# A change to a kernel

A Trainium2 kernel in Tile for eight cores. Each change is traced through the code before it is run; then its result is given, and at the end why.

## The inputs

From the reference program:

~~~python
kernel_name = 'mk_cond_resid_d1_seqx_r2_324d77'
_drawn_inputs = setup_float32
def setup_float32(seed: int=0):
    np.random.seed(seed)
    _w = jnp.asarray
    def _rec_inputs():
        import jax
        import jax.numpy as jnp
        _rk = jax.random.key(0)
        x = 7.22e-05 + 1 * jax.random.normal(jax.random.fold_in(_rk, 1), (16, 512, 1024), jnp.float32)
        _lenS = 512 - jax.random.randint(jax.random.fold_in(_rk, 7), (16,), 0, max(1, 512 // 4) + 1, jnp.int32)
        _lenS2 = 512 - jax.random.randint(jax.random.fold_in(_rk, 8), (16,), 0, max(1, 512 // 4) + 1, jnp.int32)
        cond_2048 = jax.random.bernoulli(jax.random.fold_in(_rk, 11), 0.5063, (16, 1024)).astype(jnp.float32)
        return (x, cond_2048)
    x, cond_2048 = _rec_inputs()
    def _L0_cond_setup():
        import jax, jax.numpy as jnp
        import numpy as np
        NH = 8
        NEG = -1e+30
        key = jax.random.key(0)
        k1, k2, k3, k4 = jax.random.split(key, 4)
        B, D, T = (4, 512, 1024)
        x = jax.random.normal(k1, (B, D, T), dtype=jnp.float32)
        mask = jax.random.randint(k2, (B, T), 0, 2).astype(jnp.float32)
        lim = float(np.sqrt(6.0 / (D + D)))
        Wq = jax.random.uniform(k3, (D, D), dtype=jnp.float32, minval=-lim, maxval=lim)
        Wo = jax.random.uniform(k4, (D, D), dtype=jnp.float32, minval=-lim, maxval=lim)
        return {'x': x, 'mask': mask, 'Wq': Wq, 'Wo': Wo}
    _L0_cond_all = _L0_cond_setup()
    _L0_cond_in = {k: v for k, v in _L0_cond_all.items() if k in ('Wq', 'Wo')}
    del _L0_cond_all
    return {'x': x, 'cond_2048': cond_2048, 'L0_cond_Wq': _L0_cond_in['Wq'], 'L0_cond_Wo': _L0_cond_in['Wo']}
def setup_float32(seed=0):
    import zlib
    import numpy as np
    out = dict(_drawn_inputs(seed))
    spreads = {}
    factors = {}
    for name, (base, spread) in spreads.items():
        noise = np.random.default_rng([zlib.crc32(name.encode()), seed]).standard_normal(out[name].shape)
        drawn = base * np.exp(spread * noise) if base else spread * noise
        out[name] = jnp.asarray(drawn.astype(out[name].dtype))
    for name, factor in factors.items():
        out[name] = (out[name] * factor).astype(out[name].dtype)
    return out
def setup_inputs():
    return {k: jnp.asarray(v).astype(jnp.bfloat16) for k, v in setup_float32(0).items()}
~~~

## The kernel

This version passes the check below.

~~~python
import numpy as np
from concourse import mybir
from concourse.libnrt import get_dma_mask_from_physical, logical_to_physical_core_id
BF = mybir.dt.bfloat16
F16 = mybir.dt.float16
F32 = mybir.dt.float32
I32 = mybir.dt.int32
U16 = mybir.dt.uint16
U32 = mybir.dt.uint32
AF = mybir.ActivationFunctionType
ALU = mybir.AluOpType
AX = mybir.AxisListType
ET = mybir.EngineType
NB = 2
H = 8
DK = 64
D = 512
T = 1024
NS = 576
NSG = 641
MCOL = NSG
UCOL = 0
SCALE = 0.125
QC = [[(0, 192), (192, 192), (384, 192)]] * 2
TC = [[(0, 304), (304, 352), (656, 368)]] * 2
TG = [[306, 354, 372]] * 2
NSW = 128
def input_shard_spec():
    return {
        "x": (("core_a", "core_b", "hbm"), None, None),
        "cond_2048": (("core_a", "core_b", "hbm"), None),
    }
def _consts():
    p = np.arange(128)
    cols = {}
    parts = []
    at = 0
    def put(name, a):
        nonlocal at
        a = np.asarray(a, dtype=np.float32)
        cols[name] = (at, at + a.shape[1])
        parts.append(a)
        at += a.shape[1]
    put("ident", np.eye(128))
    put("upper", (p[:, None] < p[None, :]))
    put("half", np.stack([np.broadcast_to(((p % 16) // 8 == h)[None, :], (128, 128)) for h in range(2)], 1).reshape(128, 256))
    put("sel", np.stack([(p[:, None] == 2 * np.arange(64)[None, :] + h) for h in range(2)], 1).reshape(128, 128))
    put("iota16", np.broadcast_to(np.arange(16)[None], (128, 16)))
    ic = np.concatenate([np.arange(36), np.arange(32, 36), [0]])
    put("iotac", np.broadcast_to(ic[None], (128, 41)))
    put("tval", p[:, None] * 8 + np.arange(8)[None])
    put("slot", np.stack([p, 128 + p, 256 + p, 384 + p, 512 + p % 64], 1))
    return np.concatenate(parts, 1).astype(np.float16), cols
def kernel(tc, ins, outs):
    nc = tc.nc
    out = outs[0]
    x_in, m_in, wq_in, wo_in = ins["x"], ins["cond_2048"], ins["L0_cond_Wq"], ins["L0_cond_Wo"]
    carr, cc_cols = _consts()
    ctab = nc.inline_tensor(carr)
    from contextlib import ExitStack
    es = ExitStack()
    with es:
        recvp = es.enter_context(tc.sbuf_pool(name="recv", bufs=1))
        cp = es.enter_context(tc.sbuf_pool(name="const", bufs=1))
        wp = es.enter_context(tc.sbuf_pool(name="work", bufs=1))
        xp = es.enter_context(tc.sbuf_pool(name="xi", bufs=5))
        bp = es.enter_context(tc.sbuf_pool(name="batch", bufs=2))
        pp = es.enter_context(tc.sbuf_pool(name="probs", bufs=4))
        ps_s = es.enter_context(tc.psum_pool(name="ps_s", bufs=2))
        ps_v = es.enter_context(tc.psum_pool(name="ps_v", bufs=2))
        ps_m = es.enter_context(tc.psum_pool(name="ps_m", bufs=2))
        NCH = NB * 6
        recv = [recvp.tile([128, 7, 2 * TC[k // 6][k // 2 % 3][1]], BF, name=f"recv{k}") for k in range(NCH - 4)]
        for k, old in ((8, 2), (9, 3), (10, 4), (11, 5)):
            recv.append(recv[old][:, :, 0:2 * TC[1][k // 2 % 3][1]])
        mk = cp.tile([128, NB, 8], BF, name="mk")
        ct = cp.tile([128, carr.shape[1]], F16, name="ct")
        xs = [wp.tile([128, 4, T], BF, name=f"x{b}") for b in range(NB)]
        wq = xp.tile([128, 4, D], BF, name="wq", tag="xi")
        wo = xp.tile([128, 4, D], BF, name="wo", tag="xi")
        with tc.manual_schedule(engines={ET.SP}):
            nc.sync.dma_start(out=mk[:], in_=m_in.rearrange("b (p j) -> p b j", j=8))
            nc.sync.dma_start(out=ct[:], in_=ctab[:, :])
            for pr in range(2):
                nc.sync.dma_start(out=xs[0][:, 2 * pr:2 * pr + 2], in_=x_in[0, 256 * pr:256 * (pr + 1), :].rearrange("(a p) t -> p a t", p=128))
                nc.sync.dma_start(out=wq[:, :, 256 * pr:256 * pr + 256], in_=wq_in.rearrange("(a p) i -> p a i", p=128)[:, :, 256 * pr:256 * pr + 256])
            for pr in range(2):
                nc.sync.dma_start(out=xs[1][:, 2 * pr:2 * pr + 2], in_=x_in[1, 256 * pr:256 * (pr + 1), :].rearrange("(a p) t -> p a t", p=128))
            nc.sync.dma_start(out=wo[:], in_=wo_in.rearrange("(a p) i -> p a i", p=128))
        def cst(name, lo=0, hi=None):
            a, b = cc_cols[name]
            return ct[:, a + lo:(b if hi is None else a + hi)]
        junk = cp.tile([128, 128], BF, name="junk")
        nc.vector.memset(junk[:].bitcast(U32), 0)
        one8 = cp.tile([128, 8], F32, name="one8")
        nc.vector.memset(one8[:], 1.0)
        onem = cp.tile([128, 128], F16, name="onem")
        nc.vector.memset(onem[:], 1.0)
        ident = cp.tile([128, 128], BF, name="ident")
        wqT = cp.tile([128, 4, D], BF, name="wqT")
        woT = cp.tile([128, 4, D], BF, name="woT")
        V = [wp.tile([128, 5, 4, 130], BF, name=f"V{b}") for b in range(NB)]
        qT = [wp.tile([128, 4, NS], BF, name=f"qT{b}") for b in range(NB)]
        oc = [wp.tile([128, 2, NS + 1, 2], BF, name=f"oc{b}") for b in range(NB)]
        def clear_pads(b):
            nc.gpsimd.memset(V[b][:, 4].rearrange("p a b -> p (a b)").bitcast(U32), 0)
        def warm(n):
            for _ in range(n):
                wt = ps_v.tile([128, 512], F32, name="wt", tag="pv")
                nc.tensor.matmul(wt[:], lhsT=junk[:, 0:128], rhs=junk[:].unsqueeze(1).to_broadcast([128, 4, 128]), start=True, stop=True)
        cs = cp.tile([128, NB, 8], F16, name="cs")
        rowtot = cp.tile([128, NB], F16, name="rowtot")
        offs = cp.tile([128, 2, NB], F32, name="offs")
        vi = cp.tile([128, NB, 8], I32, name="vi")
        ab = cp.tile([128, 2, NB, 8], I32, name="ab")
        abf = cp.tile([128, 2, NB, 8], F16, name="abf")
        tm = cp.tile([128, NB, 8], F16, name="tm")
        gidx = [cp.tile([128, 41], U16, name=f"gidx{b}") for b in range(NB)]
        uidx = [[cp.tile([128, -(-TG[b][c] // 16)], U16, name=f"uidx{b}_{c}") for c in range(3)] for b in range(NB)]
        valid = cp.tile([128, NB, 5], F32, name="valid")
        vm = cp.tile([128, NB, 8], F16, name="vm")
        def number_slots():
            for b in range(NB):
                nc.vector.tensor_tensor_scan(out=cs[:, b], data0=one8[:], data1=mk[:, b], initial=0.0, op0=ALU.mult, op1=ALU.add)
            nc.vector.tensor_copy(out=rowtot[:], in_=cs[:, :, 7])
            off = ps_m.tile([128, 2, NB], F32, name="off", tag="m")
            nc.tensor.matmul(off[:, 0], lhsT=cst("upper"), rhs=rowtot[:], start=True, stop=True)
            nc.tensor.matmul(off[:, 1], lhsT=onem[:], rhs=rowtot[:], start=True, stop=True)
            nc.vector.tensor_tensor(out=tm[:], in0=mk[:], in1=cst("tval").unsqueeze(1).to_broadcast([128, NB, 8]), op=ALU.mult)
            nc.vector.tensor_copy(out=ident[:], in_=cst("ident"))
            nc.vector.tensor_copy(out=offs[:], in_=off[:])
            nc.vector.scalar_tensor_tensor(out=vi[:], in0=cs[:], scalar=-1.0, in1=offs[:, 0].unsqueeze(2).to_broadcast([128, NB, 8]), op0=ALU.add, op1=ALU.add)
            nc.vector.tensor_scalar(out=ab[:, 0], in0=vi[:], scalar1=4, scalar2=None, op0=ALU.arith_shift_right)
            nc.vector.tensor_scalar(out=ab[:, 1], in0=vi[:], scalar1=15, scalar2=None, op0=ALU.bitwise_and)
            nc.vector.tensor_copy(out=abf[:], in_=ab[:])
        bmr = [cp.tile([128, 8, 8, 16], F16, name=f"bmr{b}") for b in range(NB)]
        am = [cp.tile([128, 8, 41], F16, name=f"am{b}") for b in range(NB)]
        um = [cp.tile([128, 2, 128], F16, name=f"um{b}") for b in range(NB)]
        def gather_digits(b):
            bm = cp.tile([128, 8, 16], F16, name=f"bm{b}")
            nc.vector.tensor_tensor(out=bm[:], in0=cst("iota16").unsqueeze(1).to_broadcast([128, 8, 16]), in1=abf[:, 1, b].unsqueeze(2).to_broadcast([128, 8, 16]), op=ALU.is_equal)
            nc.vector.tensor_tensor(out=am[b][:], in0=cst("iotac").unsqueeze(1).to_broadcast([128, 8, 41]), in1=abf[:, 0, b].unsqueeze(2).to_broadcast([128, 8, 41]), op=ALU.is_equal)
            nc.vector.tensor_tensor(out=bm[:], in0=bm[:], in1=tm[:, b].unsqueeze(2).to_broadcast([128, 8, 16]), op=ALU.mult)
            nc.vector.tensor_copy(out=bmr[b][:], in_=bm[:].unsqueeze(2).to_broadcast([128, 8, 8, 16]))
        def gather_index_sum(b, gp):
            for j in range(8):
                nc.tensor.matmul(gp, lhsT=bmr[b][:, j].rearrange("p a c -> p (a c)"), rhs=am[b][:, j], start=j == 0, stop=j == 7)
        def output_digits(b):
            nc.vector.scalar_tensor_tensor(out=vm[:, b], in0=vi[:, b], scalar=1.0, in1=mk[:, b], op0=ALU.add, op1=ALU.mult)
            for h in range(2):
                nc.vector.tensor_tensor(out=um[b][:, h].rearrange("p (a j) -> p a j", j=8), in0=vm[:, b].unsqueeze(1).to_broadcast([128, 16, 8]), in1=cst("half", 128 * h, 128 * h + 128).rearrange("p (a j) -> p a j", j=8), op=ALU.mult)
        def gather_index_store(b, gp):
            nc.vector.tensor_copy(out=gidx[b][:], in_=gp)
        def output_index_sum(b, up):
            for h in range(2):
                nc.tensor.matmul(up, lhsT=um[b][:, h], rhs=cst("sel", 64 * h, 64 * h + 64), start=h == 0, stop=h == 1)
        def output_index_store(b, up):
            for c in range(3):
                w = uidx[b][c].shape[1]
                lo = TC[b][c][0] // 16
                top = float(QC[b][c][0] + QC[b][c][1])
                m = min(w, 64 - lo)
                if m < w:
                    nc.vector.memset(uidx[b][c][:], 0)
                nc.vector.tensor_scalar_min(out=uidx[b][c][:, 0:m], in0=up[:, lo:lo + m], scalar1=top)
        def transpose_weight(src, dst, its, acts):
            for it in its:
                tp = ps_m.tile([128, D], BF, name="tp", tag="m")
                for ot in range(4):
                    nc.tensor.transpose(tp[:, 128 * ot:128 * (ot + 1)], src[:, ot, 128 * it:128 * (it + 1)], ident[:])
                if it in acts:
                    nc.scalar.copy(out=dst[:, it], in_=tp[:])
                else:
                    nc.vector.tensor_copy(out=dst[:, it], in_=tp[:])
        xc = [None] * NB
        xsum = [cp.tile([128, 4], F32, name=f"xsum{b}") for b in range(NB)]
        xi = {}
        def interleave(b, dt, act):
            pr, e = dt // 2, dt % 2
            if e == 0:
                xi[b, pr] = xp.tile([128, T, 2], BF, name="xi", tag="xi")
            if act:
                nc.scalar.activation(out=xi[b, pr][:, :, e], in_=xs[b][:, dt], func=AF.Copy, accum_out=xsum[b][:, dt:dt + 1])
            else:
                nc.vector.tensor_scalar(out=xi[b, pr][:, :, e], in0=xs[b][:, dt], scalar1=1.0, scalar2=None, op0=ALU.mult, op1=ALU.add, accum_out=xsum[b][:, dt:dt + 1])
        def gather_x_slot(b):
            xc[b] = bp.tile([128, 2, NSG + 1, 2], BF, name="xc")
        def gather_x(b, pr):
            nc.gpsimd.indirect_copy(
                out=xc[b][:, pr, 0:NSG, :].bitcast(U32).rearrange("p a b -> p (a b)"),
                data=xi[b, pr][:].bitcast(U32).rearrange("p a b -> p (a b)"),
                idxs=gidx[b][:, 0:41], i_know_this_is_slow=True)
        def mark_valid(b):
            nc.vector.tensor_scalar(out=valid[:, b], in0=cst("slot"), scalar1=offs[:, 1, b:b + 1], scalar2=None, op0=ALU.is_lt)
        def valid_columns(b):
            nc.gpsimd.tensor_copy(out=V[b][:, 0:4, :, 0:130:129], in_=valid[:, b, 0:4].unsqueeze(2).unsqueeze(3).to_broadcast([128, 4, 4, 2]))
            for e in range(2):
                r = slice(64 * e, 64 * e + 64)
                nc.gpsimd.tensor_copy(out=V[b][r, 4, :, 129 * e:129 * e + 1], in_=valid[r, b, 4:5].unsqueeze(1).to_broadcast([64, 4, 1]))
        def vproj(b, vp, st, dts):
            for dt in dts:
                nc.tensor.matmul(vp, lhsT=xc[b][:, dt // 2, 128 * st:128 * (st + 1), dt % 2], rhs=wqT[:, dt], start=dt == 0, stop=dt == 3)
        def vstore(b, vp, st, act):
            v3 = vp.rearrange("p (h d) -> p h d", h=4)
            vld = valid[:, b, st:st + 1]
            if st < 4:
                if act:
                    nc.scalar.activation(out=V[b][:, st, :, 1:129], in_=v3, func=AF.Copy, scale=vld)
                else:
                    nc.vector.tensor_scalar(out=V[b][:, st, :, 1:129], in0=v3, scalar1=vld, scalar2=None, op0=ALU.mult)
            else:
                for e in range(2):
                    r = slice(64 * e, 64 * e + 64)
                    nc.vector.tensor_scalar(out=V[b][r, st, :, 1 + 64 * e:65 + 64 * e], in0=v3[r, :, 64 * e:64 * e + 64], scalar1=vld[r], scalar2=None, op0=ALU.mult)
        def transpose_q(b, hp, act):
            tp = (ps_v if act and hp < 2 else ps_m).tile([128, 640], BF, name="tq", tag="pv" if act and hp < 2 else "m")
            for st in range(5):
                nc.tensor.transpose(tp[:, 128 * st:128 * (st + 1)], V[b][:, st, hp, 1:129], ident[:])
            if act and hp % 2 == 0:
                nc.scalar.copy(out=qT[b][:, hp, 0:512], in_=tp[:, 0:512])
            else:
                nc.vector.tensor_copy(out=qT[b][:, hp, 0:512], in_=tp[:, 0:512])
            nc.vector.tensor_copy(out=qT[b][0:64, hp, 512:576], in_=tp[0:64, 512:576])
            nc.vector.tensor_copy(out=qT[b][64:128, hp, 512:576], in_=tp[64:128, 576:640])
        def mean_column(b):
            for pr in range(2):
                nc.vector.tensor_scalar_mul(out=xc[b][:, pr, MCOL, :], in0=xsum[b][:, 2 * pr:2 * pr + 2], scalar1=1.0 / T)
        def uniform_sum(b, qm):
            for mt in range(4):
                for dt in range(4):
                    nc.tensor.matmul(qm[:, mt:mt + 1], lhsT=wqT[:, dt, 128 * mt:128 * (mt + 1)], rhs=xc[b][:, dt // 2, MCOL, dt % 2:dt % 2 + 1], start=dt == 0, stop=dt == 3)
        def uniform_rows(b, qm):
            qms = bp.tile([128, 4], BF, name="qms")
            nc.vector.tensor_copy(out=qms[:], in_=qm)
            return qms
        def uniform_out(b, qms):
            om = ps_m.tile([128, 8], F32, name="om", tag="m")
            for mt in range(4):
                for hp in range(4):
                    nc.tensor.matmul(om[:, mt:mt + 1], lhsT=woT[:, hp, 128 * mt:128 * (mt + 1)], rhs=qms[:, hp:hp + 1], start=hp == 0, stop=hp == 3)
            nc.vector.tensor_copy(out=oc[b][:, :, UCOL, :], in_=om[:, 0:4].rearrange("p (a e) -> p a e", e=2))
        class Chunk:
            def __init__(s, b, c):
                s.b, s.c = b, c
                s.q0, s.qn = QC[b][c]
                s.nt = -(-s.qn // 128)
                s.w = s.qn // s.nt
                s.kpt = min(4, 512 // s.qn)
                s.P = {}
                s.g = {}
                s.ctxT = None
            def units(s):
                u = [(s, hp, k0) for hp in range(4) for k0 in range(0, 4, s.kpt)]
                u.insert(2 if (s.b, s.c) == (0, 0) else 0, (s, -1, 0))
                return u
        def fill(u):
            s, hp, k0 = u
            b, q0, qn = s.b, s.q0, s.qn
            sp = ps_s.tile([128, 2, 512], F32, name="s", tag="s")
            if hp < 0:
                for h, e in ((0, 0), (2, 1), (1, 0), (3, 1), (2, 0), (0, 1), (3, 0), (1, 1)):
                    r = slice(64 * e, 64 * e + 64)
                    nc.tensor.matmul(sp[r, h // 2, (h % 2) * qn:(h % 2 + 1) * qn], lhsT=qT[b][r, h, 512:576], rhs=qT[b][r, h, q0:q0 + qn], start=True, stop=True)
                P = pp.tile([128, 4, qn], BF, name="P4", bufs=2)
                nc.scalar.activation(out=P[:].rearrange("p (a b) q -> p a (b q)", a=2), in_=sp[:, :, 0:2 * qn], func=AF.Exp, scale=SCALE)
                s.P4 = P
            else:
                for kt in range(s.kpt):
                    for e in range(2):
                        r = slice(64 * e, 64 * e + 64)
                        nc.tensor.matmul(sp[:, e, kt * qn:(kt + 1) * qn], lhsT=qT[b][r, hp, 128 * (k0 + kt):128 * (k0 + kt + 1)], rhs=qT[b][r, hp, q0:q0 + qn], start=True, stop=True)
                P = pp.tile([128, 2, s.kpt, qn], BF, name="P", tag="P")
                nc.scalar.activation(out=P[:].rearrange("p e k q -> p e (k q)"), in_=sp[:, :, 0:s.kpt * qn], func=AF.Exp, scale=SCALE)
                s.P[hp, k0] = P
        def pv(s, hp):
            b = s.b
            o2 = ps_v.tile([128, 2, 130], F32, name="pv", tag="pv")
            s.cn = getattr(s, "cn", {})
            cn = s.cn[hp] = bp.tile([128, 2, 2, DK], BF, name="cn")
            rc = bp.tile([128, 2, 2], F32, name="rc")
            nt, w = s.nt, s.w
            for ti in range(nt):
                o = ti * w
                for e in range(2):
                    for kt in range(5):
                        src = s.P[hp, kt // s.kpt * s.kpt][:, e, kt % s.kpt, o:o + w] if kt < 4 else s.P4[:, hp, o:o + w]
                        nc.tensor.matmul(o2[0:w, ti, 65 * e:65 * e + 65], lhsT=src, rhs=V[b][:, kt, hp, 65 * e:65 * e + 65], start=kt == 0, stop=kt == 4)
            nc.vector.reciprocal(rc[0:w, 0:nt], o2[0:w, 0:nt, 0:130:129])
            nc.vector.tensor_tensor(out=cn[0:w, 0:nt], in0=o2[0:w, 0:nt, 1:129].rearrange("p t (e d) -> p t e d", e=2), in1=rc[0:w, 0:nt].unsqueeze(3).to_broadcast([w, nt, 2, DK]), op=ALU.mult)
        def tail(s, hp):
            if s.ctxT is None:
                s.ctxT = bp.tile([128, 4, s.qn], BF, name="ctxT", tag=f"ctxT")
            tp = ps_m.tile([128, s.qn], BF, name="tc", tag="m")
            w = s.w
            for ti in range(s.nt):
                nc.tensor.transpose(tp[:, ti * w:ti * w + w], s.cn[hp][0:w, ti].rearrange("p e d -> p (e d)"), ident[0:w, 0:w])
            nc.vector.tensor_copy(out=s.ctxT[:, hp], in_=tp[:])
        def wo_proj(s, pr):
            b, c, q0, qn = s.b, s.c, s.q0, s.qn
            t0, tw = TC[b][c]
            op = ps_m.tile([128, 2, qn], F32, name="op", tag="m")
            for e in range(2):
                for hp in range(4):
                    nc.tensor.matmul(op[:, e], lhsT=woT[:, hp, 256 * pr + 128 * e:256 * pr + 128 * e + 128], rhs=s.ctxT[:, hp], start=hp == 0, stop=hp == 3)
            nc.vector.tensor_copy(out=oc[b][:, pr, 1 + q0:1 + q0 + qn, :].rearrange("p q e -> p e q"), in_=op[:])
            g = bp.tile([128, TG[b][c], 2], BF, name=f"g{b}{c}", tag="g", bufs=2)
            nc.gpsimd.indirect_copy(
                out=g[:].bitcast(U32).rearrange("p a b -> p (a b)"),
                data=oc[b][:, pr, 0:1 + q0 + qn].bitcast(U32).rearrange("p a b -> p (a b)"),
                idxs=uidx[b][c][:], i_know_this_is_slow=True)
            s.g[pr] = g
        def finish(s, pr):
            b, c = s.b, s.c
            t0, tw = TC[b][c]
            y = bp.tile([128, 2, tw], BF, name=f"y{b}{c}", tag="y", bufs=3)
            nc.vector.tensor_tensor(out=y[:], in0=xs[b][:, 2 * pr:2 * pr + 2, t0:t0 + tw], in1=s.g[pr][:, 0:tw, :].rearrange("p t e -> p e t"), op=ALU.add)
            ship((s.b * 3 + s.c) * 2 + pr, s.b, s.c, pr, y)
        def out_view(core, b, c, pr):
            t0, tw = TC[b][c]
            return out[core * NB + b].rearrange("(a p) t -> p a t", p=128)[:, 2 * pr:2 * pr + 2, t0:t0 + tw]
        link = [None, None]
        links = es.enter_context(ExitStack())
        def open_link(n, ks):
            links.close()
            link[0] = links.enter_context(tc.collective(replica_groups=[list(range(8))], shared_outs=[recv[k][:] for k in ks], sems=len(ks), stream=f"s{n}"))
            link[1] = ks[0]
        def ship(k, b, c, pr, y):
            yf = y[:].rearrange("p a t -> p (a t)")
            if k in (8, 10):
                open_link(k, (k, k + 1))
            cc, sem = link[0], link[0].sems[k - link[1]]
            for arm in tc.SwitchCoreId([ET.Pool, ET.SP], n=NSW):
                me = arm.logical % 8
                root = logical_to_physical_core_id(arm.logical - me, arm.node_id_4)
                if me == 0:
                    cc.wait_entry_barrier(synchronizes=[])
                    tot = 0
                    for r in range(1, 8):
                        ph = logical_to_physical_core_id(arm.logical + r, arm.node_id_4)
                        tot += bin(get_dma_mask_from_physical(ph, root)).count("1")
                    nc.sync.dma_start(out=out_view(0, b, c, pr), in_=y[:])
                    cc.wait_inc(sem, tot, acquire=[recv[k][:]])
                    for r in range(1, 8):
                        nc.sync.dma_start(out=out_view(r, b, c, pr), in_=recv[k][:, r - 1].rearrange("p (a t) -> p a t", a=2))
                else:
                    mask = get_dma_mask_from_physical(int(arm) % 128, root)
                    cc.remote_dma(recv[k][:, me - 1], yf, remote_sem=sem, pid=root % 8, routing_id=arm.pa.rid, dma_engine_mask=mask)
        with tc.manual_schedule(engines={ET.PE, ET.DVE, ET.Activation, ET.Pool}):
            clear_pads(0)
            open_link(0, range(8))
            warm(6)
            number_slots()
            warm(8)
            gather_digits(0)
            gp = ps_m.tile([128, 41], F32, name="gp", tag="m")
            gather_index_sum(0, gp[:])
            gather_index_store(0, gp[:])
            for b in range(NB):
                mark_valid(b)
            interleave(0, 0, True)
            interleave(0, 1, True)
            gather_x_slot(0)
            gather_x(0, 0)
            warm(2)
            transpose_weight(wq, wqT, (0, 1), (1,))
            interleave(0, 2, True)
            interleave(0, 3, False)
            gather_x(0, 1)
            valid_columns(0)
            clear_pads(1)
            valid_columns(1)
            warm(3)
            transpose_weight(wq, wqT, (2, 3), (3,))
            va = [ps_s.tile([128, 2, 512], F32, name="s", tag="s") for _ in range(2)]
            v4 = ps_m.tile([128, D], F32, name="vp", tag="m")
            vps = [va[st // 2][:, st % 2] for st in range(4)] + [v4[:]]
            for st in range(5):
                vproj(0, vps[st], st, (0, 1))
            gather_digits(1)
            for b in range(NB):
                output_digits(b)
            mean_column(0)
            for dt in range(4):
                interleave(1, dt, dt % 2 == 0)
            gather_x_slot(1)
            mean_column(1)
            for st in range(5):
                vproj(0, vps[st], st, (2, 3))
            misc = ps_m.tile([128, 256], F32, name="misc", tag="m")
            gp, ups, qm0 = misc[:, 0:41], [misc[:, 64 + 64 * b:128 + 64 * b] for b in range(NB)], misc[:, 192:196]
            gather_index_sum(1, gp)
            for b in range(NB):
                output_index_sum(b, ups[b])
            uniform_sum(0, qm0)
            for st in range(5):
                vstore(0, vps[st], st, st in (0, 2, 3))
            gather_index_store(1, gp)
            for b in range(NB):
                output_index_store(b, ups[b])
            qms0 = uniform_rows(0, qm0)
            for pr in range(2):
                gather_x(1, pr)
            warm(2)
            chunks = [Chunk(b, c) for b in range(NB) for c in range(3)]
            units = [u for s in chunks for u in s.units()]
            qm = {}
            def vpiece(st):
                vp = ps_m.tile([128, D], F32, name="vp", tag="m")
                vproj(1, vp[:], st, range(4))
                vstore(1, vp[:], st, False)
            extra = {}
            def place(i, f):
                extra.setdefault(i, []).append(f)
            for hp in range(4):
                transpose_q(0, hp, True)
            fill(units[0])
            place(0, lambda: transpose_weight(wo, woT, (0, 1), ()))
            place(1, lambda: transpose_weight(wo, woT, (2, 3), ()))
            place(3, lambda: uniform_out(0, qms0))
            for st in range(5):
                place(8 + 2 * st, lambda st=st: vpiece(st))
            for hp in range(4):
                place(18 + 2 * hp, lambda hp=hp: transpose_q(1, hp, False))
            def uniform1():
                qp = ps_m.tile([128, 8], F32, name="qp", tag="m")
                uniform_sum(1, qp[:, 0:4])
                qm[1] = uniform_rows(1, qp[:, 0:4])
            place(21, uniform1)
            place(23, lambda: uniform_out(1, qm[1]))
            later, after = {}, {}
            done = set()
            for i, (s, hp, k0) in enumerate(units):
                if 0 < i + 1 < len(units):
                    fill(units[i + 1])
                for f in extra.pop(i, []):
                    f()
                for f in after.pop(i, []):
                    f()
                for f in later.pop(i, []):
                    f()
                if hp >= 0 and k0 + s.kpt >= 4:
                    ok = max(i, units.index((s, -1, 0)))
                    after.setdefault(ok + 1, []).append(lambda s=s, h=hp: pv(s, h))
                    later.setdefault(ok + 3, []).append(lambda s=s, h=hp: tail(s, h))
                    if hp == 3:
                        later.setdefault(ok + 4, []).append(lambda s=s: wo_proj(s, 0))
                        later.setdefault(ok + 4, []).append(lambda s=s: wo_proj(s, 1))
                        later.setdefault(ok + 5, []).append(lambda s=s: finish(s, 0))
                        later.setdefault(ok + 6, []).append(lambda s=s: finish(s, 1))
            for i in sorted(after):
                for f in after[i]:
                    f()
            for i in sorted(later):
                for f in later[i]:
                    f()
~~~

## The check

Each version is built for the chip and then run in the instruction-level simulator with its race detector on. The run must end, and the outputs must be finite and agree with the reference within bounds. A version can fail by a data race, a semaphore race, a deadlock, NaN or inf, wrong values, a read of memory that it has not written, or a refusal by the build. The simulator fills memory that was never written with NaN and refuses most reads of bytes that still belong to an earlier tile. Tile gives a tile its slot at its first write; tiles of one tag take their slots in the order in which the code first writes them, while other ready work may be reordered; a deadlock over slots is found when the kernel is built. The race detector takes semaphore waits and drains, with what follows from them, as order. Queue order serves between TensorE's matmuls and transposes, except in the row-tile case below; on another engine it does not order a compute instruction's write after an earlier compute instruction's read, whatever the distance. It also counts as data races, when nothing orders them, two engines on one PSUM bank and 32-partition quadrant, reads included; two matmuls from different row tiles of one tiling mode into one bank and quadrant; and two Pool instructions in which different Q7 cores both read or both write the same 16 partitions, the cores being counted from each operand's start partition. A wait on an engine's compute instruction covers its earlier compute instructions. Most reads of SBUF or PSUM bytes last written under another tensor's name are refused, padding included.

## Change 1, to the kernel above

~~~diff
--- before.py
+++ after.py
@@ -21,9 +21,9 @@
 MCOL = NSG
 UCOL = 0
 SCALE = 0.125
-QC = [[(0, 192), (192, 192), (384, 192)]] * 2
-TC = [[(0, 304), (304, 352), (656, 368)]] * 2
-TG = [[306, 354, 372]] * 2
+QC = [[(0, 128), (128, 192), (320, 256)], [(0, 192), (192, 256), (448, 128)]]
+TC = [[(0, 192), (192, 336), (528, 496)], [(0, 304), (304, 464), (768, 256)]]
+TG = [[192, 336, 498], [306, 468, 258]]
 NSW = 128
 def input_shard_spec():
     return {
@@ -71,7 +71,7 @@
         ps_m = es.enter_context(tc.psum_pool(name="ps_m", bufs=2))
         NCH = NB * 6
         recv = [recvp.tile([128, 7, 2 * TC[k // 6][k // 2 % 3][1]], BF, name=f"recv{k}") for k in range(NCH - 4)]
-        for k, old in ((8, 2), (9, 3), (10, 4), (11, 5)):
+        for k, old in ((8, 4), (9, 5), (10, 2), (11, 3)):
             recv.append(recv[old][:, :, 0:2 * TC[1][k // 2 % 3][1]])
         mk = cp.tile([128, NB, 8], BF, name="mk")
         ct = cp.tile([128, carr.shape[1]], F16, name="ct")
@@ -244,7 +244,7 @@
                 s.b, s.c = b, c
                 s.q0, s.qn = QC[b][c]
                 s.nt = -(-s.qn // 128)
-                s.w = s.qn // s.nt
+                s.at = [ti * (s.qn - 128) for ti in range(s.nt)]
                 s.kpt = min(4, 512 // s.qn)
                 s.P = {}
                 s.g = {}
@@ -278,9 +278,9 @@
             s.cn = getattr(s, "cn", {})
             cn = s.cn[hp] = bp.tile([128, 2, 2, DK], BF, name="cn")
             rc = bp.tile([128, 2, 2], F32, name="rc")
-            nt, w = s.nt, s.w
+            nt, w = s.nt, 128
             for ti in range(nt):
-                o = ti * w
+                o = s.at[ti]
                 for e in range(2):
                     for kt in range(5):
                         src = s.P[hp, kt // s.kpt * s.kpt][:, e, kt % s.kpt, o:o + w] if kt < 4 else s.P4[:, hp, o:o + w]
@@ -291,9 +291,8 @@
             if s.ctxT is None:
                 s.ctxT = bp.tile([128, 4, s.qn], BF, name="ctxT", tag=f"ctxT")
             tp = ps_m.tile([128, s.qn], BF, name="tc", tag="m")
-            w = s.w
             for ti in range(s.nt):
-                nc.tensor.transpose(tp[:, ti * w:ti * w + w], s.cn[hp][0:w, ti].rearrange("p e d -> p (e d)"), ident[0:w, 0:w])
+                nc.tensor.transpose(tp[:, s.at[ti]:s.at[ti] + 128], s.cn[hp][:, ti].rearrange("p e d -> p (e d)"), ident[:])
             nc.vector.tensor_copy(out=s.ctxT[:, hp], in_=tp[:])
         def wo_proj(s, pr):
             b, c, q0, qn = s.b, s.c, s.q0, s.qn
@@ -418,15 +417,15 @@
             place(1, lambda: transpose_weight(wo, woT, (2, 3), ()))
             place(3, lambda: uniform_out(0, qms0))
             for st in range(5):
-                place(8 + 2 * st, lambda st=st: vpiece(st))
+                place(6 + 2 * st, lambda st=st: vpiece(st))
             for hp in range(4):
-                place(18 + 2 * hp, lambda hp=hp: transpose_q(1, hp, False))
+                place(15 + 2 * hp, lambda hp=hp: transpose_q(1, hp, False))
             def uniform1():
                 qp = ps_m.tile([128, 8], F32, name="qp", tag="m")
                 uniform_sum(1, qp[:, 0:4])
                 qm[1] = uniform_rows(1, qp[:, 0:4])
-            place(21, uniform1)
-            place(23, lambda: uniform_out(1, qm[1]))
+            place(17, uniform1)
+            place(21, lambda: uniform_out(1, qm[1]))
             later, after = {}, {}
             done = set()
             for i, (s, hp, k0) in enumerate(units):
~~~

### Trace

1. The diff, hunk by hunk.
 - `QC`, `TC`, `TG`: query, token and gather widths now differ per chunk and batch. This reaches P, P4, ctxT, y, g, uidx, recv and the PSUM score, context and output tiles.
 - recv aliases: k=8,9 now lie on recv4,5 and k=10,11 on recv2,3, as column slices.
 - `s.at` replaces `s.w`: query subtile starts.
 - `pv`: `w = 128` and start `s.at[ti]`.
 - `tail`: transposes of 128 rows into `tp` at `s.at[ti]`.
 - Placement: `vpiece` at 6..14, `transpose_q` at 15..21, `uniform1` at 17, `uniform_out` at 21.

2. Coverage. The token widths 192+336+496 and 304+464+256 both give 1024. The query widths 128+192+256 and 192+256+128 both give 576. All TC starts (192, 528, 304, 768) are multiples of 16, which `TC[b][c][0] // 16` needs.

3. Can a token need a slot past its chunk's `top`? `output_index_store` clamps silently, so an overflow would give wrong values. With mask probability 0.5063, 192 tokens expect 97 slots (deviation 6.9) against 128, and 528 expect 267 (11.5) against 320. Likewise 304 expect 154 (8.7) against 192, and 768 expect 389 (13.9) against 448. Each bound is more than four deviations away, at least as loose as the old 656 tokens against 384. Only eight rows use each bound, so an overflow is improbable, though the drawn masks are not printed.

4. uidx widths. TG 192, 336, 498 give 12, 21, 32 columns; 306, 468, 258 give 20, 30, 17. For 498, lo=33, so m=31<32 and the memset fills the last column. For 258, lo=48, so m=16<17 and it is again memset. The others fit within 64. Surplus tokens, such as 464..467, clamp to top 448, and `data=oc[b][:, pr, 0:1 + q0 + qn]` has 449 entries. Each TG is at least its TC, so `s.g[pr][:, 0:tw, :]` stays inside.

5. PSUM widths. `kpt` is 4, 2, 2 for qn 128, 192, 256, so a score half uses 512, 384 or 512 fp32, at most one bank. For `hp < 0`, `(h % 2 + 1) * qn` reaches 512, again one bank. `op` at qn=256 is 2·256·4 = 2048 bytes, exactly a bank. The row tiles in `fill` still write separate banks (index e), or separate partition halves for the P4 unit.

6. Overlapping subtiles. qn=128 gives nt=1, at=[0]; 192 gives [0,64]; 256 gives [0,128]. Slices end at 128, 192 and 256, so none leaves P. For 192, queries 64..127 are computed twice and `tp[:, 64:128]` is written twice. Both writes hold the same context rows, from TensorE with K=128, and the Trainium skill's PSUM page says matmul writes land in issue order. A 2-byte transpose never accumulates, by the same page, and its starts 0, 64, 128 are word-aligned with even length. The second write is a plain repeat.

7. Are all 128 rows of `cn` written? `rc[0:w, 0:nt]` and `cn[0:w, 0:nt]` use w=128, and `tail` reads only ti below nt. For qn=128 the unused ti=1 is never read.

8. Unit numbering: b0c0 0–4, b0c1 5–13, b0c2 14–22, b1c0 23–31, b1c1 32–40, b1c2 41–45. b0c0 runs hp0, hp1, P4, hp2, hp3. Then ok=2 for hp0 and hp1 (pv at 3, tail at 5), ok=3 for hp2 (pv 4, tail 6), ok=4 for hp3 (pv 5, tail 7).

9. P has four slots: at iteration 3 `fill(units[4])` takes the fourth, before pv(hp0) and pv(hp1). `fill(units[5])` is P4. `fill(units[6])` takes hp0's P, which was read by pv at iteration 3. In a kpt=2 chunk, units j..j+3 are live when pv reads j and j+1, again four.

10. `cn` has two slots, yet pv(hp2) at 4 and pv(hp3) at 5 come in code before tail(hp0) and tail(hp1) at 5. Is this a cycle? VectorE's multiply for hp2 waits for the TensorE transpose of hp0. Before that transpose TensorE has `fill(units[6])` and the pv(hp3) matmuls. The fill's score slot depends on ScalarE. pv(hp3)'s `o2` takes hp1's `pv` slot, already read by VectorE at iteration 3. So TensorE reaches tail(hp0).

11. Does tail(hp0) need VectorE work stuck behind that multiply? Its "m" tile follows `om` of iteration 3, whose copy precedes the wait; nothing is placed at 4 or 5. tail(hp1) takes the other "m" slot, also drained earlier. Both transposes run, both `cn` slots free, and VectorE resumes with hp2, hp3 and the two copies. The wait stalls but does not loop, and slots are first written in code order.

12. The end: in b1c2, pv at 43,44,45,46 and tail at 45,46,47,48. pv(hp2) at 45 precedes tail(hp0) in the same iteration, and pv(hp3) in the leftover `after` precedes tail(hp1). TensorE's pv matmuls need only `o2` slots read one iteration earlier, and the "m" slots were last used by `wo_proj` at 44 and by tail(hp0) at 45. tail(hp0)'s copy precedes the hp3 multiply in VectorE order. No cycle arises.

13. Moved placements. V[1] is complete at 14, before `transpose_q(1, 0)` at 15; hp=3 lands at 21, before `fill(units[23])` at iteration 22. `qm[1]` is set at 17 and read at 21. UCOL of oc[1] is written at 21, before b1c0's `wo_proj` at 35. For b0, woT is done at 1, UCOL at 3 and `wo_proj` at 8.

14. recv. Widths of k=0..7 sum to the old value: 192+336+496+304 = 1328 = 304+352+368+304. Slices are 928 of 992 and 512 of 672 columns. Before a sender can use k=8, k=4's data must have been taken: `cc.wait_inc(sem, tot, acquire=[recv[k][:]])` and the seven reads stay ahead in the root's SP stream, and `open_link` declares the recv slices as `shared_outs`. How the collective orders entry against those reads is not printed; the alias is a view of the same tensor, so its name does not change. That the slices are now strided in `shared_outs` is likewise decided out of sight.

15. Space: P +2048, P4 +1024, ctxT +1024, g about +1 KiB, y +1536 bytes. The pools total roughly 196,500 bytes per partition against about 212,992, leaving 16 KiB.

16. Weighing: no fault was found. The riskiest new access is the third `cn` write before the first `cn` read in code order. It is closed by `ps_v` and `ps_m` having two buffers each already drained, so TensorE reaches the transposes in `tail`. Remaining doubts are the sliced recv reuse and the mask bounds. The version is expected to pass.

Verdict before the run: it passes the check (chance of passing: 83 in 100).

### Result

The version passed the check.

## Why change 1 passed

A near version read memory that it had not written, or went out of bounds:

~~~text
concourse.bass_interp.WorkerFailure: Worker process crashed during simulation: 3 (exit code 1), 5 (exit code 1), 7 (exit code 1)
Worker 3 raised RuntimeError: Attempt to read data for sbuf tensor qT1_160 (id: 29) accessed memory that's uninitialized
(The other workers' errors are in this exception's `raised`, and on stderr.)
~~~

From that version to this one:

~~~diff
--- before.py
+++ after.py
@@ -420,5 +420,5 @@
                 place(6 + 2 * st, lambda st=st: vpiece(st))
             for hp in range(4):
-                place(16 + 2 * hp, lambda hp=hp: transpose_q(1, hp, False))
+                place(15 + 2 * hp, lambda hp=hp: transpose_q(1, hp, False))
             def uniform1():
                 qp = ps_m.tile([128, 8], F32, name="qp", tag="m")
~~~

The tightest place is the placement of batch 1's query transposes. With `QC` now 128, 192, 256 wide for batch 0, its chunks hold 5, 9 and 9 units, so batch 1's first unit is number 23; in the passing kernel it was 27. That unit is `(s, -1, 0)`, and `fill` for `hp < 0` reads `qT[b][r, h, 512:576]` and the query columns for all four h.

The loop calls `fill(units[i + 1])` before `extra.pop(i, [])`, so `fill(units[23])` runs at iteration 22, ahead of whatever is placed at 22. The near version's `place(16 + 2 * hp, ...)` put hp=3 at 22, after that read. Its message, a read of uninitialized `qT1_160`, fits: hp 0, 1 and 2 were written at 16, 18 and 20, so only the `h` = 3 matmuls of this fill read a part that `transpose_q(1, 3, False)` had yet to write. The new `place(15 + 2 * hp, ...)` gives 15, 17, 19, 21, so the last write is traced one iteration earlier. The lower bound holds too: `vpiece` ends at 14, before the transpose at 15 reads V[1]. The rule that decides, that a matmul may not read a part of a tile before that part is written, comes from the check and the message; the order comes from the code. In the passing kernel the last transpose at 24 preceded the fill at iteration 26.

On a chip. No chip run of this version is shown, and a pass in the simulator leaves that open.

The trace in hindsight. The forecast was right. Step 13 decided it: hp=3 "lands at 21, before `fill(units[23])` at iteration 22". Step 16 named the `cn` reuse as riskiest, while the margin of one iteration lay in step 13.

False, step 12: pv needs "only `o2` slots read one iteration earlier". With two "pv" slots, pv(hp2) at 45 reuses hp0's from 43 and pv(hp3) at 46 reuses hp1's from 44: two iterations.

False, step 14: `cc.wait_inc` does not "stay ahead in the root's SP stream". By default it executes nothing; later accesses of `recv[k]` wait.

Steps 3 and 14 left the drawn masks and the collective's ordering unproved; the pass settles both for this check's inputs and the simulator only.

To carry over. When a change of chunk widths renumbers a loop's units, recompute the iteration that first reads each placed result, counting that `fill(units[i + 1])` runs before the work placed at i.
